# Placement of the first-layer feed-forward matmuls and their Gelu within the attention schedule of the tensor and scalar engines

A Trainium2 kernel in raw Bass, reviewed for correctness before it was run.

## The reference

~~~python
import numpy as np
import jax
import jax.numpy as jnp
def _softmax(x, axis=-1):
    return jax.nn.softmax(x, axis=axis)
def _gelu(x):
    return jax.nn.gelu(x, approximate=True)
def _silu(x):
    return jax.nn.silu(x)
def _sigmoid(x):
    return jax.nn.sigmoid(x)
def _layernorm(x, axis=-1, eps=1e-05):
    m = jnp.mean(x, axis=axis, keepdims=True)
    v = jnp.var(x, axis=axis, keepdims=True)
    return (x - m) / jnp.sqrt(v + eps)
def _scatter_add(tgt, idx, src, axis=0):
    return tgt.at[idx].add(src)
def _segment_sum(src, seg, n):
    return jax.ops.segment_sum(src, seg, n)
kernel_name = 'mk_hybrid_d1_jaxref_r8_73b810'
def setup_inputs(seed: int=0):
    np.random.seed(seed)
    _w = jnp.asarray
    def _L0_attn_a_setup():
        import math
        import jax, jax.numpy as jnp
        import numpy as np
        L, D, H, F = (4, 128, 16, 512)
        HD = D // H
        EPS = 1e-05
        def get_alibi_slopes(num_heads):
            closest = 2 ** math.floor(math.log2(num_heads))
            base = 2 ** (-2 ** (-(math.log2(closest) - 3)))
            slopes = base ** np.arange(1, closest + 1)
            if closest != num_heads:
                extra_base = 2 ** (-2 ** (-(math.log2(2 * closest) - 3)))
                extra = extra_base ** np.arange(1, 2 * (num_heads - closest) + 1, 2)
                slopes = np.concatenate([slopes, extra])
            return jnp.asarray(slopes, dtype=jnp.float32)
        def build_mask(num_heads, T):
            pos = jnp.arange(T)
            dist = pos[None, :] - pos[:, None]
            alibi = get_alibi_slopes(num_heads)[:, None, None] * dist[None]
            causal = jnp.where(dist > 0, -jnp.inf, 0.0).astype(jnp.float32)
            return causal[None] + alibi
        def layer_norm(x, w, b):
            mu = jnp.mean(x, axis=-1, keepdims=True)
            var = jnp.mean(jnp.square(x - mu), axis=-1, keepdims=True)
            return (x - mu) * jax.lax.rsqrt(var + EPS) * w + b
        def mha(x, mask, Wi, bi, Wo, bo):
            B, T, _ = x.shape
            qkv = x @ Wi.T + bi
            q, k, v = jnp.split(qkv, 3, axis=-1)
            q = q.reshape(B, T, H, HD).transpose(0, 2, 1, 3)
            k = k.reshape(B, T, H, HD).transpose(0, 2, 1, 3)
            v = v.reshape(B, T, H, HD).transpose(0, 2, 1, 3)
            scores = jnp.einsum('bhqd,bhkd->bhqk', q, k) / math.sqrt(HD)
            scores = scores + mask[None]
            attn = jax.nn.softmax(scores, axis=-1)
            out = jnp.einsum('bhqk,bhkd->bhqd', attn, v)
            out = out.transpose(0, 2, 1, 3).reshape(B, T, D)
            return out @ Wo.T + bo
        key = jax.random.key(seed)
        ks = jax.random.split(key, 13)
        s = 0.02
        inp = {'x': jax.random.normal(ks[0], (2, 256, D), dtype=jnp.float32), 'in_proj_w': jax.random.normal(ks[1], (L, 3 * D, D), dtype=jnp.float32) * s, 'in_proj_b': jnp.zeros((L, 3 * D), dtype=jnp.float32), 'out_proj_w': jax.random.normal(ks[2], (L, D, D), dtype=jnp.float32) * s, 'out_proj_b': jnp.zeros((L, D), dtype=jnp.float32), 'ffn1_w': jax.random.normal(ks[3], (L, F, D), dtype=jnp.float32) * s, 'ffn1_b': jnp.zeros((L, F), dtype=jnp.float32), 'ffn2_w': jax.random.normal(ks[4], (L, D, F), dtype=jnp.float32) * s, 'ffn2_b': jnp.zeros((L, D), dtype=jnp.float32), 'ln1_w': jnp.ones((L, D), dtype=jnp.float32), 'ln1_b': jnp.zeros((L, D), dtype=jnp.float32), 'ln2_w': jnp.ones((L, D), dtype=jnp.float32), 'ln2_b': jnp.zeros((L, D), dtype=jnp.float32), 'final_w': jnp.ones((D,), dtype=jnp.float32), 'final_b': jnp.zeros((D,), dtype=jnp.float32)}
        return inp
    _L0_attn_a_in = _L0_attn_a_setup()
    def _L0_attn_b_setup():
        import jax, jax.numpy as jnp
        import numpy as np
        D_MODEL = 128
        NUM_HEADS = 16
        D_K = D_MODEL // NUM_HEADS
        ROPE_THETA = 10000.0
        MAX_SEQ_LEN = 256
        def _rope_tables():
            dim_index = jnp.arange(D_K // 2, dtype=jnp.float32)
            pos = jnp.arange(MAX_SEQ_LEN, dtype=jnp.float32)
            theta_inv = ROPE_THETA ** (-2.0 * dim_index / D_K)
            ang = pos[:, None] * theta_inv[None, :]
            return (jnp.sin(ang), jnp.cos(ang))
        def _apply_rope(x, positions, sin, cos):
            s = sin[positions]
            c = cos[positions]
            x_even = x[..., ::2]
            x_odd = x[..., 1::2]
            y_even = x_even * c - x_odd * s
            y_odd = x_even * s + x_odd * c
            y = jnp.stack([y_even, y_odd], axis=-1)
            return y.reshape(x.shape)
        key = jax.random.key(seed)
        k0, k1, k2, k3, k4 = jax.random.split(key, 5)
        std = np.sqrt(2.0 / (D_MODEL + D_MODEL))
        in_features = jax.random.normal(k0, (2, 256, D_MODEL), dtype=jnp.float32)
        W_q = jax.random.normal(k1, (D_MODEL, D_MODEL), dtype=jnp.float32) * std
        W_k = jax.random.normal(k2, (D_MODEL, D_MODEL), dtype=jnp.float32) * std
        W_v = jax.random.normal(k3, (D_MODEL, D_MODEL), dtype=jnp.float32) * std
        W_o = jax.random.normal(k4, (D_MODEL, D_MODEL), dtype=jnp.float32) * std
        return {'in_features': in_features, 'W_q': W_q, 'W_k': W_k, 'W_v': W_v, 'W_o': W_o}
    _L0_attn_b_in = _L0_attn_b_setup()
    def _L0_ffn_setup():
        import jax, jax.numpy as jnp
        import numpy as np
        import math
        MAX_NORM = 0.95
        CURVATURE = 1.0
        TOP_K = 2
        EPS = 1e-07
        def _project_to_ball(x):
            norm = jnp.clip(jnp.linalg.norm(x, axis=-1, keepdims=True), EPS, None)
            scale = jnp.where(norm > MAX_NORM, MAX_NORM / norm, jnp.ones_like(norm))
            return x * scale
        key = jax.random.key(seed)
        ks = jax.random.split(key, 8)
        B, N, D, E, F = (2, 256, 128, 8, 512)
        x = jax.random.normal(ks[0], (B, N, D), dtype=jnp.float32)
        c = jax.random.normal(ks[1], (E, D), dtype=jnp.float32)
        centroids = c / jnp.linalg.norm(c, axis=-1, keepdims=True) * 0.5
        Wp = jax.random.normal(ks[2], (D, D), dtype=jnp.float32) * 0.02
        bp = jnp.zeros((D,), dtype=jnp.float32)
        W1 = jax.random.normal(ks[3], (E, D, F), dtype=jnp.float32) * 0.02
        b1 = jnp.zeros((E, F), dtype=jnp.float32)
        W2 = jax.random.normal(ks[4], (E, F, D), dtype=jnp.float32) * 0.02
        b2 = jnp.zeros((E, D), dtype=jnp.float32)
        return {'x': x, 'centroids': centroids, 'Wp': Wp, 'bp': bp, 'W1': W1, 'b1': b1, 'W2': W2, 'b2': b2}
    _L0_ffn_in = _L0_ffn_setup()
    _d = {'L0_attn_a_x': _L0_attn_a_in['x'], 'L0_attn_a_in_proj_w': _L0_attn_a_in['in_proj_w'], 'L0_attn_a_in_proj_b': _L0_attn_a_in['in_proj_b'], 'L0_attn_a_out_proj_w': _L0_attn_a_in['out_proj_w'], 'L0_attn_a_out_proj_b': _L0_attn_a_in['out_proj_b'], 'L0_attn_a_ffn1_w': _L0_attn_a_in['ffn1_w'], 'L0_attn_a_ffn1_b': _L0_attn_a_in['ffn1_b'], 'L0_attn_a_ffn2_w': _L0_attn_a_in['ffn2_w'], 'L0_attn_a_ffn2_b': _L0_attn_a_in['ffn2_b'], 'L0_attn_a_ln1_w': _L0_attn_a_in['ln1_w'], 'L0_attn_a_ln1_b': _L0_attn_a_in['ln1_b'], 'L0_attn_a_ln2_w': _L0_attn_a_in['ln2_w'], 'L0_attn_a_ln2_b': _L0_attn_a_in['ln2_b'], 'L0_attn_a_final_w': _L0_attn_a_in['final_w'], 'L0_attn_a_final_b': _L0_attn_a_in['final_b'], 'L0_attn_b_W_q': _L0_attn_b_in['W_q'], 'L0_attn_b_W_k': _L0_attn_b_in['W_k'], 'L0_attn_b_W_v': _L0_attn_b_in['W_v'], 'L0_attn_b_W_o': _L0_attn_b_in['W_o'], 'L0_ffn_centroids': _L0_ffn_in['centroids'], 'L0_ffn_Wp': _L0_ffn_in['Wp'], 'L0_ffn_bp': _L0_ffn_in['bp'], 'L0_ffn_W1': _L0_ffn_in['W1'], 'L0_ffn_b1': _L0_ffn_in['b1'], 'L0_ffn_W2': _L0_ffn_in['W2'], 'L0_ffn_b2': _L0_ffn_in['b2']}
    _x0 = _d['L0_attn_a_x']
    _d['L0_attn_a_x'] = jax.random.normal(jax.random.fold_in(jax.random.key(seed), 1), (8, 512, 128), dtype=_x0.dtype)
    del _x0
    return _d
def reference(L0_attn_a_x, L0_attn_a_in_proj_w, L0_attn_a_in_proj_b, L0_attn_a_out_proj_w, L0_attn_a_out_proj_b, L0_attn_a_ffn1_w, L0_attn_a_ffn1_b, L0_attn_a_ffn2_w, L0_attn_a_ffn2_b, L0_attn_a_ln1_w, L0_attn_a_ln1_b, L0_attn_a_ln2_w, L0_attn_a_ln2_b, L0_attn_a_final_w, L0_attn_a_final_b, L0_attn_b_W_q, L0_attn_b_W_k, L0_attn_b_W_v, L0_attn_b_W_o, L0_ffn_centroids, L0_ffn_Wp, L0_ffn_bp, L0_ffn_W1, L0_ffn_b1, L0_ffn_W2, L0_ffn_b2):
    def _L0_attn_a_ref(x, in_proj_w, in_proj_b, out_proj_w, out_proj_b, ffn1_w, ffn1_b, ffn2_w, ffn2_b, ln1_w, ln1_b, ln2_w, ln2_b, final_w, final_b):
        import math
        import jax, jax.numpy as jnp
        import numpy as np
        L, D, H, F = (4, 128, 16, 512)
        HD = D // H
        EPS = 1e-05
        def get_alibi_slopes(num_heads):
            closest = 2 ** math.floor(math.log2(num_heads))
            base = 2 ** (-2 ** (-(math.log2(closest) - 3)))
            slopes = base ** np.arange(1, closest + 1)
            if closest != num_heads:
                extra_base = 2 ** (-2 ** (-(math.log2(2 * closest) - 3)))
                extra = extra_base ** np.arange(1, 2 * (num_heads - closest) + 1, 2)
                slopes = np.concatenate([slopes, extra])
            return jnp.asarray(slopes, dtype=jnp.float32)
        def build_mask(num_heads, T):
            pos = jnp.arange(T)
            dist = pos[None, :] - pos[:, None]
            alibi = get_alibi_slopes(num_heads)[:, None, None] * dist[None]
            causal = jnp.where(dist > 0, -jnp.inf, 0.0).astype(jnp.float32)
            return causal[None] + alibi
        def layer_norm(x, w, b):
            mu = jnp.mean(x, axis=-1, keepdims=True)
            var = jnp.mean(jnp.square(x - mu), axis=-1, keepdims=True)
            return (x - mu) * jax.lax.rsqrt(var + EPS) * w + b
        def mha(x, mask, Wi, bi, Wo, bo):
            B, T, _ = x.shape
            qkv = x @ Wi.T + bi
            q, k, v = jnp.split(qkv, 3, axis=-1)
            q = q.reshape(B, T, H, HD).transpose(0, 2, 1, 3)
            k = k.reshape(B, T, H, HD).transpose(0, 2, 1, 3)
            v = v.reshape(B, T, H, HD).transpose(0, 2, 1, 3)
            scores = jnp.einsum('bhqd,bhkd->bhqk', q, k) / math.sqrt(HD)
            scores = scores + mask[None]
            attn = jax.nn.softmax(scores, axis=-1)
            out = jnp.einsum('bhqk,bhkd->bhqd', attn, v)
            out = out.transpose(0, 2, 1, 3).reshape(B, T, D)
            return out @ Wo.T + bo
        T = x.shape[1]
        mask = build_mask(H, T)
        for i in range(L):
            xn = layer_norm(x, ln1_w[i], ln1_b[i])
            x = x + mha(xn, mask, in_proj_w[i], in_proj_b[i], out_proj_w[i], out_proj_b[i])
            xn = layer_norm(x, ln2_w[i], ln2_b[i])
            h = jax.nn.gelu(xn @ ffn1_w[i].T + ffn1_b[i], approximate=False)
            x = x + (h @ ffn2_w[i].T + ffn2_b[i])
        return layer_norm(x, final_w, final_b)
    def _L0_attn_b_ref(in_features, W_q, W_k, W_v, W_o):
        import jax, jax.numpy as jnp
        import numpy as np
        D_MODEL = 128
        NUM_HEADS = 16
        D_K = D_MODEL // NUM_HEADS
        ROPE_THETA = 10000.0
        MAX_SEQ_LEN = 256
        def _rope_tables():
            dim_index = jnp.arange(D_K // 2, dtype=jnp.float32)
            pos = jnp.arange(MAX_SEQ_LEN, dtype=jnp.float32)
            theta_inv = ROPE_THETA ** (-2.0 * dim_index / D_K)
            ang = pos[:, None] * theta_inv[None, :]
            return (jnp.sin(ang), jnp.cos(ang))
        def _apply_rope(x, positions, sin, cos):
            s = sin[positions]
            c = cos[positions]
            x_even = x[..., ::2]
            x_odd = x[..., 1::2]
            y_even = x_even * c - x_odd * s
            y_odd = x_even * s + x_odd * c
            y = jnp.stack([y_even, y_odd], axis=-1)
            return y.reshape(x.shape)
        B, S, _ = in_features.shape
        sin, cos = _rope_tables()
        positions = jnp.arange(S)
        def proj(W):
            y = jnp.einsum('bsd,od->bso', in_features, W)
            return y.reshape(B, S, NUM_HEADS, D_K).transpose(0, 2, 1, 3)
        Q = _apply_rope(proj(W_q), positions, sin, cos)
        K = _apply_rope(proj(W_k), positions, sin, cos)
        V = proj(W_v)
        scores = jnp.einsum('bhnd,bhmd->bhnm', Q, K) / jnp.sqrt(jnp.float32(D_K))
        causal = jnp.tril(jnp.ones((S, S), dtype=bool))
        scores = jnp.where(causal[None, None], scores, -jnp.inf)
        attn = jax.nn.softmax(scores, axis=-1)
        head = jnp.einsum('bhnm,bhmd->bhnd', attn, V)
        head = head.transpose(0, 2, 1, 3).reshape(B, S, D_MODEL)
        return jnp.einsum('bso,do->bsd', head, W_o.T.T) if False else jnp.einsum('bsi,oi->bso', head, W_o)
    def _L0_ffn_ref(x, centroids, Wp, bp, W1, b1, W2, b2):
        import jax, jax.numpy as jnp
        import numpy as np
        import math
        MAX_NORM = 0.95
        CURVATURE = 1.0
        TOP_K = 2
        EPS = 1e-07
        def _project_to_ball(x):
            norm = jnp.clip(jnp.linalg.norm(x, axis=-1, keepdims=True), EPS, None)
            scale = jnp.where(norm > MAX_NORM, MAX_NORM / norm, jnp.ones_like(norm))
            return x * scale
        B, N, D = x.shape
        E = centroids.shape[0]
        x_hyper = _project_to_ball(x @ Wp + bp)
        c_proj = _project_to_ball(centroids)
        x_norm_sq = jnp.sum(x_hyper * x_hyper, axis=-1)
        c_norm_sq = jnp.sum(c_proj * c_proj, axis=-1)
        x_norm_sq = jnp.clip(x_norm_sq, None, 0.99)
        c_norm_sq = jnp.clip(c_norm_sq, None, 0.99)
        dot = jnp.einsum('bnd,ed->bne', x_hyper, c_proj)
        diff_sq = jnp.maximum(x_norm_sq[..., None] + c_norm_sq - 2.0 * dot, 0.0)
        denom = (1.0 - x_norm_sq)[..., None] * (1.0 - c_norm_sq) + EPS
        arg = jnp.clip(1.0 + 2.0 * diff_sq / denom, 1.0 + EPS, None)
        dist = jnp.arccosh(arg)
        routing_logits = -dist / math.sqrt(CURVATURE)
        top_v, top_i = jax.lax.top_k(routing_logits, TOP_K)
        top_w = jax.nn.softmax(top_v, axis=-1)
        comb = jnp.sum(jax.nn.one_hot(top_i, E, dtype=x.dtype) * top_w[..., None], axis=2)
        h = jax.nn.gelu(jnp.einsum('bnd,edf->bnef', x, W1) + b1, approximate=False)
        y = jnp.einsum('bnef,efd->bned', h, W2) + b2
        out = jnp.einsum('bne,bned->bnd', comb, y)
        return out
    x = L0_attn_a_x
    x = x + _L0_attn_a_ref(_layernorm(x, axis=-1), L0_attn_a_in_proj_w, L0_attn_a_in_proj_b, L0_attn_a_out_proj_w, L0_attn_a_out_proj_b, L0_attn_a_ffn1_w, L0_attn_a_ffn1_b, L0_attn_a_ffn2_w, L0_attn_a_ffn2_b, L0_attn_a_ln1_w, L0_attn_a_ln1_b, L0_attn_a_ln2_w, L0_attn_a_ln2_b, L0_attn_a_final_w, L0_attn_a_final_b)
    x = x + _L0_ffn_ref(_layernorm(x, axis=-1), L0_ffn_centroids, L0_ffn_Wp, L0_ffn_bp, L0_ffn_W1, L0_ffn_b1, L0_ffn_W2, L0_ffn_b2)
    x = x + _L0_attn_b_ref(_layernorm(x, axis=-1), L0_attn_b_W_q, L0_attn_b_W_k, L0_attn_b_W_v, L0_attn_b_W_o)
    x = x + _L0_ffn_ref(_layernorm(x, axis=-1), L0_ffn_centroids, L0_ffn_Wp, L0_ffn_bp, L0_ffn_W1, L0_ffn_b1, L0_ffn_W2, L0_ffn_b2)
    return x
_drawn_inputs = setup_inputs
def setup_inputs(seed=0):
    import zlib
    import numpy as np
    out = dict(_drawn_inputs(seed))
    spreads = {'L0_attn_a_in_proj_b': (0.0, 0.267),
     'L0_attn_a_out_proj_b': (0.0, 0.1),
     'L0_attn_a_ffn1_b': (0.0, 0.1),
     'L0_attn_a_ffn2_b': (0.0, 0.1),
     'L0_attn_a_ln1_w': (1.0, 0.6),
     'L0_attn_a_ln1_b': (0.0, 0.8),
     'L0_attn_a_ln2_w': (1.0, 0.6),
     'L0_attn_a_ln2_b': (0.0, 0.8),
     'L0_attn_a_final_w': (1.0, 0.2),
     'L0_attn_a_final_b': (0.0, 0.1),
     'L0_ffn_bp': (0.0, 0.1),
     'L0_ffn_b1': (0.0, 0.441),
     'L0_ffn_b2': (0.0, 0.1)}
    factors = {'L0_attn_a_in_proj_w': 2.745}
    for name, (base, spread) in spreads.items():
        noise = np.random.default_rng([zlib.crc32(name.encode()), seed]).standard_normal(out[name].shape)
        drawn = base * np.exp(spread * noise) if base else spread * noise
        out[name] = jnp.asarray(drawn.astype(out[name].dtype))
    for name, factor in factors.items():
        out[name] = (out[name] * factor).astype(out[name].dtype)
    return out
~~~

## The kernel before

This version passed the check below.

Parts that the change does not touch are left out, as marked.

~~~python
import math
from contextlib import ExitStack
import numpy as np
import concourse.bass as bass
from concourse import mybir
F32 = mybir.dt.float32
BF16 = mybir.dt.bfloat16
ALU = mybir.AluOpType
ACT = mybir.ActivationFunctionType
AX = mybir.AxisListType
P = 128
D = 128
T = 512
TT = T // P
JOBS = 8
H, HD = 16, 8
LAYERS = 4
FT = 4
E = 8
EPS = 1e-5
NEG = -3.0e38
SHIFT = 24.0
N_CONST = 21
ONES_PAIR = float(np.array([0x3F803F80], np.uint32).view(np.float32)[0])
NPART = 3
ROW_ALIBI = NPART * NPART * HD
N_ALIBI = 12
ROW_MAX = 96
ROWS = ROW_MAX + NPART
LOADS = 2 * NPART
PAIRS = H // 2
QUADS = H // 4
CPP = 5
CHUNKS = PAIRS * CPP
CPQ = 2 * CPP
HCOLS = 1536
PCOLS = 1280
SKEW = 2 * CPP
AP_QKV, AP_BV, AP_COL, AP_N = 0, 384, 512, 516
FP_W1, FP_W2, FP_B2, FP_WO, FP_BO, FP_COL, FP_N = 0, 512, 1024, 1152, 1280, 1408, 1414
BP_N = 6 * D
MP_C, MP_WP, MP_BP, MP_B1, MP_N = 0, 8, 136, 137, 137 + 32
STREAMS = (6, 2)
GROUPS = len(STREAMS)
TILE = 256
CAPS = tuple(n * T for n in STREAMS)
GTILES = tuple((2 * n + E * (TILE - 1)) // TILE for n in CAPS)
GROWS = tuple(E * n + (k - 2 * n // TILE) * TILE for n, k in zip(CAPS, GTILES))
GBASE = (0, GROWS[0])
ETILES = sum(GTILES)
WN = 2 * FT * P + FT + D
DEEP = 6
CLEAR = N_ALIBI * H * T // D
CLEARS = -(-sum(GROWS) // CLEAR)
TAIL_LEAD, TAIL_RATE = 4, 1.5
SPREAD = (6, 9, 11, 14, 16, 18, 22, 25)
HEAD_LAG = 13
def _plain(eng):
    eng.get_value_cache().nocache = True
def hybrid_kernel(nc, x, apack, fpack, final, bpack, mpack, b2e, w1e, w2e,
                  alibi, rope, out, part_scr):
    ctx = ExitStack()
    with ctx:
        def sb(name, shape, dt=F32):
            return ctx.enter_context(nc.sbuf_tensor(name, shape, dt))
        def sem(name):
            return ctx.enter_context(nc.semaphore(name))
# ... lines 68 to 92 left out
        QS = [sb(f"QS{i}", [P, H, T], BF16) for i in range(2)]
        KS = [sb(f"KS{i}", [P, H, T], BF16) for i in range(2)]
        V = [sb(f"V{i}", [P, TT, H, HD + 1]) for i in range(4)]
        big = sb("big", [P, 12288])
        Pq = [big[:, n * 4 * HCOLS:(n + 1) * 4 * HCOLS].rearrange("p (h c) -> p h c", h=4) for n in range(2)]
        WX = WN + 2 * D
# ... lines 99 to 117 left out
        OT = sb("OT", [P, QUADS, T])
# ... lines 119 to 125 left out
        R = sb("R", [P, TT, E + 1])
# ... lines 127 to 151 left out
        x_rows = nc.dram_tensor("x_rows", [sum(GROWS), D], F32, kind="Internal").ap()
        e_pack = nc.dram_tensor("e_pack", [E, P, WN], F32, kind="Internal").ap()
        y_rows = nc.dram_tensor("y_rows", [sum(GROWS), D], F32, kind="Internal").ap()
        bank = [ctx.enter_context(nc.psum_tensor(f"bank{i}", [P, T], F32)) for i in range(8)]
# ... lines 156 to 279 left out
        A_CHUNKS = [[(0, 0, 3)], [(0, 0, 2), (0, 384, 0)], [(1, 0, 3)], [(1, 0, 2), (1, 384, 0)],
                    [(0, 0, 1), (1, 256, 1)]]
        B_CHUNKS = [[(0, 0, 0)], [(0, 0, 1), (0, 384, 3)], [(1, 0, 0)], [(1, 0, 1), (1, 384, 3)],
                    [(0, 0, 2), (1, 256, 2)]]
        KT_COL = [0, 512, 1024, 896]
# ... lines 285 to 317 left out
        ROPE_EACH = 4
        ENC = LAYERS * JOBS
        CLEARED = ENC - JOBS + 2
# ... lines 321 to 329 left out
        LN_B = JOBS + ENC
        XT_B = ENC
# ... lines 332 to 339 left out
        ROUTE = ENC - JOBS
        COMBINE_FROM, COMBINE_EVERY = (HEAD_LAG - 2, 7), 6
        COMBINE = {4: (-2, 25), 5: (-2, 35), 6: (-1, 10), 7: (-1, 20)}
        COMBINE_BESIDE = 4
        @block.tensor
        def _(pe):
# ... lines 346 to 393 left out
            def attention(base, jobs, rope_job):
# ... lines 395 to 402 left out
                def project(b, j, k):
                    if k == 0:
                        pe.wait_ge(xnT_ready, b + j + 1)
                        if j % 4 == 0:
                            pe.wait_ge(apack_loaded, 4 * (b + j) + 16)
                    else:
                        pe.wait_ge(qk_ready, 2 * (b + j) + 1)
                    mm(bankF[:], ap_sb[:, k * D:(k + 1) * D], xnT[:], start=True, stop=True).then_inc(proj_ready, 1)
                def project_rope(b, j, k):
                    if k == 0:
                        pe.wait_ge(xnT_ready, XT_B + j + 1)
                    else:
                        pe.wait_ge(rproj_used, ROPE_EACH * j + k)
                    mm(bankF[:], bp_sb[:, k * D:(k + 1) * D], xnT[:], start=True, stop=True).then_inc(rproj_ready, 1)
                def project_v(b, j):
                    if rope_job:
                        pe.wait_ge(rproj_used, ROPE_EACH * (j + 1))
                        wv = bp_sb[:, 4 * D:5 * D]
                    else:
                        pe.wait_ge(qk_ready, 2 * (b + j) + 2)
                        wv = ap_sb[:, 2 * D:3 * D]
                    for t in range(TT):
                        last = mm(bankF[:, t * D:(t + 1) * D], xnT[:, t * P:(t + 1) * P], wv, start=True, stop=True)
                    last.then_inc(proj_ready, 1)
                def pass_a(b, j, c):
                    pair, k = divmod(c, CPP)
                    if c % CPQ == 0:
                        pe.wait_ge(stack_loaded[pair // 2], LOADS * 16 * (b + j + 1))
                    if c == 0:
                        if j > 0:
                            pe.wait_ge(a_used, CHUNKS * (b + j))
                        elif rope_job:
                            pe.wait_ge(ey_added, ETILES)
                    elif j > 0 or c >= 3:
                        pe.wait_ge(a_used, CHUNKS * (b + j) + c - 2)
                    Q, K, bk = QS[j % 2], KS[j % 2], bankA[c % 3]
                    for n, (h, col, t) in enumerate(A_CHUNKS[k]):
                        hh, w = 2 * pair + h, (t + 1) * P
                        mm(bk[:, col:col + w], Q[0:ROW_MAX, hh, t * P:(t + 1) * P], K[0:ROW_MAX, hh, 0:w],
                           start=True, stop=False)
                        last = mm(bk[:, col + w - P:col + w], ident_b[:], mask_a[:], start=False, stop=True)
                    last.then_inc(a_ready, 1)
                def pass_b(b, j, c):
                    pair, k = divmod(c, CPP)
                    if c == 0:
                        pe.wait_ge(m_loaded, 48 * (b + j + 1))
                    if j > 0 or c >= 2:
                        pe.wait_ge(exp_done, CHUNKS * (b + j) + c - 1)
                    Q, K, bk = QS[j % 2], KS[j % 2], bankB[c % 2]
                    for n, (h, col, t) in enumerate(B_CHUNKS[k]):
                        hh, w = 2 * pair + h, T - t * P
                        last = mm(bk[:, col:col + w], K[0:ROWS, hh, t * P:(t + 1) * P], Q[0:ROWS, hh, t * P:T],
                           start=(n == 0 or b + j < CLEARED), stop=(b + j < CLEARED))
                    if b + j >= CLEARED:
                        tiles_of_rows = bk[:].rearrange("p (n c) -> p n c", c=P)
                        blocks = tiles_of_rows[:, 0:TT:(4, 3, 4, 3, 2)[k], :]
                        last = mm(blocks, ident_b[:], mask_b[:].unsqueeze(1).broadcast_to([P, 2 if k in (1, 3, 4) else 1, P]),
                                  start=False, stop=True)
                    last.then_inc(b_ready, 1)
                def pv(b, j, g, tiles_of_keys):
                    if tiles_of_keys[0] == 0:
                        if b + j < CLEARED:
                            pe.wait_ge(future_cleared, 4 * (QUADS * (b + j) + g + 1))
                        else:
                            pe.wait_ge(exp_done, CHUNKS * (b + j) + CPQ * (g + 1))
                        if g == 0:
                            pe.wait_ge(v_ready, b + j + 1)
                        if j > 0 or g > 0:
                            pe.wait_ge(ot_done, QUADS * (b + j) + g)
                    for kt in tiles_of_keys:
                        for h in range(4):
                            last = mm(bankPV[32 * h:32 * h + HD + 1, kt * P:T], V[j % 4][:, kt, 4 * g + h, :],
                                      Pq[g % 2][:, h, KT_COL[kt]:KT_COL[kt] + T - kt * P],
                                      start=(kt == 0), stop=(kt == TT - 1))
                    if kt == TT - 1:
                        last.then_inc(pv_done, 1)
                def ot_transposes(b, j, t):
                    if t == 0:
                        pe.wait_ge(ot_done, QUADS * (b + j + 1))
                        if rope_job and j > 0:
                            pe.wait_ge(slots_ready, JOBS + j)
                            if last_of_group(j - 1):
                                pe.wait_ge(table_step, 12 * group(JOBS + j - 1) + 1)
                        if j > 0:
                            pe.wait_ge(x_added if rope_job else f_added, 2 * (b + j) - 1)
                    else:
                        pe.wait_ge(norm_done, TT * (b + j) + t)
                    for g in range(QUADS):
                        last = nc.tensor.transpose(bankR[:, g * P:(g + 1) * P], OT[:, g, t * P:(t + 1) * P], ident[:])
                    last.then_inc(otT_ready, 1)
                def attn_transposes(b, j):
                    pe.wait_ge(norm_done, TT * (b + j + 1))
                    for t in range(TT):
                        last = nc.tensor.transpose(bankR[:, t * P:(t + 1) * P], attn[:, t, :], ident[:])
                    last.then_inc(attnT_made, 1)
                def out_project(b, j):
                    pe.wait_ge(attnT_ready, b + j + 1)
                    if not rope_job and j % 4 == 0:
                        pe.wait_ge(fpack_loaded, 4 * (b + j) + 16)
                    wo = bp_sb[:, 5 * D:6 * D] if rope_job else fp_sb[:, FP_WO:FP_WO + D]
                    for t in range(TT):
                        last = mm(bankR[:, t * D:(t + 1) * D], attnT[:, t * P:(t + 1) * P], wo, start=True, stop=True)
                    last.then_inc(o_ready, 1)
                def max_transposes(b, j):
                    pe.wait_ge(mparts_ready, b + j + 1)
                    if j >= 2 and not rope_job:
                        pe.wait_ge(gelu_done, FT * (b + j - 1))
                    else:
                        pe.wait_ge(v_ready, b + min(j + 1, jobs - 1) + 1)
                    for t in range(TT):
                        last = nc.tensor.transpose(mT_ps[:, t * P:(t + 1) * P],
                                                   mparts[:, t, :], ident_b[:])
                    last.then_inc(mT_made, 1)
                def ffn_xt(b, j):
                    if j > ROUTE:
                        pe.wait_ge(route_step, 18 * (j - ROUTE - 1) + 1)
                    transposes(fxn_ready, b + j, fxt_ready)
                def ffn_up(b, j, ft):
                    if ft == 0:
                        pe.wait_ge(fxnT_ready, b + j + 1)
                    if ft >= 2:
                        pe.wait_ge(gelu_done, FT * (b + j) + ft - 1)
                    mm(bankG[ft][:], fp_sb[:, FP_W1 + ft * P:FP_W1 + (ft + 1) * P], xnT[:],
                       start=True, stop=True).then_inc(h_ready, 1)
                def ffn_down(b, j, t):
                    if t == 0:
                        pe.wait_ge(gelu_done, FT * (b + j + 1))
                        if j > ROUTE:
                            pe.wait_ge(slot_step, 3 * (j - ROUTE - 1) + 1)
                            if last_of_group(j - ROUTE - 1):
                                pe.wait_ge(table_step, 12 * group(j - ROUTE - 1) + 1)
                    for ft in range(FT):
                        last = mm(bankR[:, t * D:(t + 1) * D], fhT[:, ft, t * P:(t + 1) * P],
                                  fp_sb[:, FP_W2 + ft * D:FP_W2 + (ft + 1) * D],
                                  start=(ft == 0), stop=(ft == FT - 1))
                    if t == TT - 1:
                        last.then_inc(y_ready, 1)
                extras = [(xt, 2, (0, 1))]
                if rope_job:
                    extras += [(lambda b, j, k=k: project_rope(b, j, k), 2, (3 + 2 * k, 1)) for k in range(4)]
                    extras += [(project_v, 2, (12, 1))]
                else:
                    extras += [(lambda b, j, k=k: project(b, j, k), 2, (4 + 3 * k, 1)) for k in range(2)]
                    extras += [(project_v, 2, (10, 1))]
                if not rope_job:
                    extras += [(lambda b, j, ft=ft: ffn_up(b, j, ft), -1, ((26, 1), (27, 1), (30, 0), (30, 0))[ft])
                               for ft in range(FT)]
                second = ((22, 1), (23, 1), (25, 1)) if rope_job else ((30, 0),) * 3
                third = ((32, 1), (33, 1), (34, 1)) if rope_job else ((33, 1), (34, 1), (35, 1))
                for g, rel, at in ((0, 0, ((14, 1), (18, 1), (19, 1))), (1, 0, second), (2, 0, third)):
                    for n, kts in enumerate(((0,), (1,), (2, 3))):
                        extras += [(lambda b, j, g=g, kts=kts: pv(b, j, g, kts), rel, at[n])]
                for n, kts in enumerate(((0,), (1,), (2, 3))):
                    extras += [(lambda b, j, kts=kts: pv(b, j, 3, kts) if b + j < CLEARED else None, -1, (2 + n, 1)),
                               (lambda b, j, kts=kts: pv(b, j, 3, kts) if b + j >= CLEARED else None, -1, (1 + n, 1))]
                extras += [(lambda b, j, t=t: ot_transposes(b, j, t), -1, (7 + 2 * t, 1)) for t in range(TT)]
                extras += [(attn_transposes, -1, (15, 1)), (out_project, -1, (17, 1)), (max_transposes, 1, (31 if rope_job else 34, 1))]
                if not rope_job:
                    extras += [(ffn_xt, -1, (24, 1))]
                    extras += [(lambda b, j, t=t: ffn_down(b, j, t), -1, (35 + t, 1)) for t in range(TT)]
                if rope_job:
                    route = ((route_transposes, -1, 22), (route_project, -1, 23), (route_dots, -1, 25), (route_ranks, -2, 3))
                    extras += [(lambda b, j, what=what: what(JOBS + j), rel, (pos, 1)) for what, rel, pos in route]
                else:
                    route = ((route_transposes, 17), (route_project, 19), (route_dots, 22), (route_ranks, 33))
                    extras += [(lambda b, j, what=what: what(j - ROUTE) if j >= ROUTE else None, -2, (pos, 1))
                               for what, pos in route]
                return lambda i, pos: position(base, i, pos, jobs, pass_a, pass_b, extras)
            def rows_to_columns(round_, i):
                n = round_ * ETILES + i
                pe.wait_ge(w_loaded[i % DEEP], 2 * 16 * (slot_loads(round_, i % DEEP) + i // DEEP + 1))
                if i == 0:
                    jobs = ENC + round_ * JOBS
                    pe.wait_ge(a_used, CHUNKS * jobs)
                    pe.wait_ge(exp_done, CHUNKS * jobs)
                if n >= 1:
                    pe.wait_ge(exT_ready, n)
                for h in range(2):
                    last = nc.tensor.transpose(bankX[:, h * P:(h + 1) * P], xrows[i % DEEP][:, h, :], ident[:])
                last.then_inc(ex_ready, 1)
            def up(round_, i):
                n = round_ * ETILES + i
                pe.wait_ge(exT_ready, n + 1)
                for ft in range(FT):
                    if n >= 1 and ft % 2 == 0:
                        pe.wait_ge(egelu_done, FT * (n - 1) + ft + 2)
                    mm(bankH[ft // 2][:, (ft % 2) * TILE:(ft % 2 + 1) * TILE], W1[i % DEEP][:, ft * P:(ft + 1) * P],
                       xcols[n % 2], start=True, stop=True).then_inc(eh_ready, 1)
            def down(round_, i):
                n = round_ * ETILES + i
                pe.wait_ge(egelu_done, FT * (n + 1))
                if n >= 2:
                    pe.wait_ge(ey_added, n - 1)
                for h in range(2):
                    for ft in range(FT):
                        last = mm(bankY[n % 2][:, h * D:(h + 1) * D], hT[n % 2][:, ft, h * P:(h + 1) * P],
                                  W2[i % DEEP][:, ft, :], start=(ft == 0), stop=(ft == FT - 1))
                last.then_inc(ey_ready, 1)
            def tile(round_, i, half_tile):
                if half_tile == 0:
                    if i == 0:
                        rows_to_columns(round_, 0)
                    up(round_, i)
                    if i + 1 < ETILES:
                        rows_to_columns(round_, i + 1)
                else:
                    if i >= 1:
                        down(round_, i - 1)
                    if i == ETILES - 1:
                        down(round_, i)
            pe.wait_ge(const_done, N_CONST)
            pe.wait_ge(pv_clear, 1)
            pe.wait_ge(load_const, 16 * 3)
            pe.wait_ge(c_step, 1)
            mm(bankR[:, 0:E], ones_square, cn[:, 0, :], start=True, stop=True).then_inc(c_made, 1)
            order(attention(0, ENC, False), attention(ENC, JOBS, True), tile, lambda round_, q: None)
        @block.scalar
        def _(act):
            A = nc.scalar.activation
            def route_columns(S):
                act.wait_ge(rxt_made, S + 1)
                A(xnT2[:], bankT[S // JOBS][:], ACT.Copy).then_inc(rxnT_ready, 1)
            def route_squares(S):
                act.wait_ge(xp_ready, S + 1)
                bk = bankT[S // JOBS]
                A(xpT, bk[:], ACT.Identity, bias=mp_sb[:, MP_BP:MP_BP + 1]).then_inc(xpT_ready, 1)
                A(sqT[S // JOBS], bk[:], ACT.Square, bias=mp_sb[:, MP_BP:MP_BP + 1]).then_inc(xpT_ready, 1)
            def attention(base, jobs, rope_job):
                def xnt(b, j):
                    act.wait_ge(xt_ready, (XT_B + j if rope_job else b + j) + 1)
                    if not rope_job and j % 4 == 0:
                        act.wait_ge(apack_loaded, 4 * (b + j) + 16)
                    if rope_job:
                        A(xnT[:], bankF[:], ACT.Copy).then_inc(xnT_ready, 1)
                    else:
                        A(xnT[:], bankF[:], ACT.Identity, bias=ap_sb[:, AP_COL + 1:AP_COL + 2],
                          scale=ap_sb[:, AP_COL:AP_COL + 1]).then_inc(xnT_ready, 1)
                def evac_qk(b, j, k):
                    if k == 0 and j % 4 == 0:
                        A(bqs[:], ap_sb[:, AP_COL + 2:AP_COL + 3], ACT.Copy, scale=1.0 / math.sqrt(HD)).then_inc(bqs_ready, 4)
                        act.wait_ge(bqs_ready, b + j + 4)
                    act.wait_ge(proj_ready, 3 * (b + j) + k + 1)
                    if k == 0 and j >= 1:
                        act.wait_ge(p3_ready, 2 * (b + j))
                    if k == 0:
                        A(qk[:, 0, :], bankF[:], ACT.Identity, bias=bqs[:], scale=1.0 / math.sqrt(HD)).then_inc(qk_ready, 1)
                    else:
                        A(qk[:, 1, :], bankF[:], ACT.Identity,
                          bias=ap_sb[:, AP_COL + 3:AP_COL + 4]).then_inc(qk_ready, 1)
                def exps(b, j, c):
                    pair, k = divmod(c, CPP)
                    g = pair // 2
                    if c % CPQ == 0 and (j > 0 or g >= 2):
                        act.wait_ge(pv_done, QUADS * (b + j) + g - 1)
                    if c == 0 and j == 0 and rope_job:
                        for n in range(3):
                            act.wait_ge(y_stored[n], 16 * len(range(n, ETILES, 3)))
                    act.wait_ge(b_ready, CHUNKS * (b + j) + c + 1)
                    bk = bankB[c % 2]
                    h0 = 2 * (pair % 2)
                    if k < 4:
                        dst = Pq[g % 2][:, h0 + k // 2, (k % 2) * T:(k % 2) * T + T]
                        src = bk[:]
                    else:
                        dst = Pq[g % 2][:, h0:h0 + 2, 2 * T:PCOLS]
                        src = bk[:].rearrange("p (h c) -> p h c", h=2)
                    A(dst, src, ACT.Exp).then_inc(exp_done, 1)
                def evac_ot(b, j, g):
                    act.wait_ge(pv_done, QUADS * (b + j) + g + 1)
                    if g == 0 and j > 0:
                        act.wait_ge(otT_ready, TT * (b + j))
                    A(OT[:, g, :], bankPV[:], ACT.Copy).then_inc(ot_done, 1)
                def evac_attn(b, j):
                    act.wait_ge(attnT_made, b + j + 1)
                    A(attnT[:], bankR[:], ACT.Copy).then_inc(attnT_ready, 1)
                extras = [(xnt, 2, (1, 1))]
                if not rope_job:
                    extras += [(lambda b, j, k=k: evac_qk(b, j, k), 2, (5 + 3 * k, 0)) for k in range(2)]
                extras += [(lambda b, j: evac_ot(b, j, 3) if b + j >= CLEARED else None, -1, (4, 1)),
                           (lambda b, j: evac_ot(b, j, 3) if b + j < CLEARED else None, -1, (5, 1))]
                extras += [(lambda b, j, g=g, at=at: evac_ot(b, j, g), 0, (at, 1)) for g, at in enumerate((20, 26 if rope_job else 30, 35 if rope_job else 36))]
                extras += [(evac_attn, -1, (15, 1))]
                def ffn_x(b, j):
                    act.wait_ge(fxt_ready, b + j + 1)
                    A(xnT[:], bankF[:], ACT.Identity, bias=fp_sb[:, FP_COL + 1:FP_COL + 2],
                      scale=fp_sb[:, FP_COL:FP_COL + 1]).then_inc(fxnT_ready, 1)
                def ffn_gelu(b, j):
                    if j >= 1:
                        act.wait_ge(y_ready, b + j)
                    for ft in range(FT):
                        act.wait_ge(h_ready, FT * (b + j) + ft + 1)
                        A(fhT[:, ft, :], bankG[ft][:], ACT.Gelu,
                          bias=fp_sb[:, FP_COL + 2 + ft:FP_COL + 3 + ft]).then_inc(gelu_done, 1)
                if not rope_job:
                    extras += [(ffn_x, -1, (25, 1)), (ffn_gelu, -1, (27, 1))]
                if rope_job:
                    route = ((route_columns, 22), (route_squares, 24))
                    extras += [(lambda b, j, what=what: what(JOBS + j), -1, (pos, 1)) for what, pos in route]
                else:
                    route = ((route_columns, 18), (route_squares, 20))
                    extras += [(lambda b, j, what=what: what(j - ROUTE) if j >= ROUTE else None, -2, (pos, 1))
                               for what, pos in route]
                return lambda i, pos: position(base, i, pos, jobs, None, exps, extras)
            act.wait_ge(const_done, N_CONST)
            act.wait_ge(load_const, 16 * 3)
            def columns(round_, i):
                n = round_ * ETILES + i
                if i == 0:
                    act.wait_ge(pv_done, QUADS * (ENC + round_ * JOBS))
                act.wait_ge(ex_ready, n + 1)
                A(xcols[n % 2], bankX[:, 0:TILE], ACT.Copy).then_inc(exT_ready, 1)
            def tile(round_, i, half_tile):
                n = round_ * ETILES + i
                if half_tile:
                    if i + 1 < ETILES:
                        columns(round_, i + 1)
                    return
                if i == 0:
                    columns(round_, 0)
                if n >= 2:
                    act.wait_ge(ey_ready, n - 1)
                for ft in range(FT):
                    if ft % 2 == 0:
                        act.wait_ge(eh_ready, FT * n + ft + 2)
                    A(hT[n % 2][:, ft, :], bankH[ft // 2][:, (ft % 2) * TILE:(ft % 2 + 1) * TILE], ACT.Gelu,
                      bias=B1[i % DEEP][:, ft:ft + 1]).then_inc(egelu_done, 1)
            order(attention(0, ENC, False), attention(ENC, JOBS, True), tile, lambda round_, q: None)
        @block.vector
        def _(dve):
            v = nc.vector
            def ln_stats(n, J, steps=ln_step):
                ch = Chain(dve, steps, n, 3)
                for t in range(TT):
                    last = v.bn_stats(stats[:, t, :], tile1(xs, J, t))
                ch.link(last)
                v.tensor_copy(spare[:, 0:1], half[:, 0:1])
                for t in range(TT):
                    last = v.bn_aggr(mv[:, t, :], stats[:, t, :])
                ch.link(last)
                ch.link(v.tensor_scalar(veps[:], mv[:, :, 1], EPS, None, ALU.add), wait=False)
                ch.end()
            def ln_apply(n, J, power=rstd_ready, done=xn_ready, in_place=False):
                dve.wait_ge(power, n + 1)
                for t in range(TT):
                    row = tile1(xs, J, t)
                    last = v.tensor_scalar(row if in_place else xn[:, t, :], row, mv[:, t, 0:1], rstd[:, t:t + 1],
                                           ALU.subtract, ALU.mult)
                last.then_inc(done, 1)
            def route_stats(n, M):
                ch = Chain(dve, rln_step, n, 3)
                for t in range(TT):
                    last = v.bn_stats(rstats[:, t, :], xs[:, M * TT + t, :])
                ch.link(last)
                for t in range(TT):
                    last = v.bn_aggr(rmv[:, t, :], rstats[:, t, :])
                ch.link(last)
                ch.link(v.tensor_scalar(rveps[:], rmv[:, :, 1], EPS, None, ALU.add), wait=False)
                ch.end()
            def final_apply(M):
                dve.wait_ge(rrstd_ready, 2 * M + 1)
                for t in range(TT):
                    row = xs[:, M * TT + t, :]
                    last = v.tensor_scalar(row, row, rmv[:, t, 0:1], rrstd[:, t:t + 1], ALU.subtract, ALU.mult)
                last.then_inc(rfin_step, 1)
            def expert_apply(S, n):
                M = S % JOBS
                dve.wait_ge(rrstd_ready, n + 1)
                if S >= 2:
                    dve.wait_ge(x_scattered[S % 2], 16 * 2 * TT * (S // 2))
                if S >= JOBS and M < 2:
                    dve.wait_ge(combined, JOBS)
                for t in range(TT):
                    last = v.tensor_scalar(xnR[:, S % 2, t, :], xs[:, M * TT + t, :], rmv[:, t, 0:1], rrstd[:, t:t + 1],
                                           ALU.subtract, ALU.mult)
                last.then_inc(rxn_ready, 1)
            n2, nrm, sc, xn2, omx, mn, t1_, t2_, ra, rb, i1, i2 = (s4[:, i, :] for i in range(12))
            dot, t1, a, ap1, ss, am1, oh1, oh2, den, pick = (s8[:, i, :, :] for i in range(10))
            def b8(x):
                return x.unsqueeze(2).broadcast_to([P, TT, E])
            def row8(x):
                return x.unsqueeze(1).broadcast_to([P, TT, E])
            def distances(S):
                ch = Chain(dve, route_step, S, 18)
                dve.wait_ge(r_ready, S + 1)
                bk = bankT[S // JOBS]
                ch.link(v.tensor_copy(R[:], bk[:, 0:64].rearrange("p (t c) -> p t c", t=TT)[:, :, 0:E + 1]))
                ch.link(v.tensor_copy(n2, R[:, :, E]), wait=False)
            def distances_2(S):
                ch = Chain(dve, route_step, S, 18, 2)
                dve.wait_ge(route_pow, 2 * S + 1)
                ch.link(v.tensor_scalar(nrm, nrm, 1e-7, None, ALU.max))
                ch.link(v.reciprocal(sc, nrm))
                ch.link(v.tensor_scalar(sc, sc, 0.95, 1.0, ALU.mult, ALU.min))
                ch.link(v.tensor_tensor(xn2, n2, sc, ALU.mult))
                ch.link(v.tensor_tensor(xn2, xn2, sc, ALU.mult))
                ch.link(v.tensor_scalar(xn2, xn2, 0.99, None, ALU.min))
                v.tensor_scalar(omx, xn2, -1.0, 1.0, ALU.mult, ALU.add)
                ch.link(v.tensor_tensor(dot, R[:, :, 0:E], b8(sc), ALU.mult))
                ch.link(v.scalar_tensor_tensor(out=t1, in0=dot, scalar=-2.0, in1=row8(cn[:, 2, :]),
                                               op0=ALU.mult, op1=ALU.add))
            def distances_3(S):
                ch = Chain(dve, route_step, S, 18, 10)
                ch.link(v.tensor_tensor(t1, t1, b8(xn2), ALU.add))
                ch.link(v.tensor_tensor(den, b8(omx), row8(cn[:, 1, :]), ALU.mult))
                ch.link(v.tensor_scalar(den, den, 1e-7, None, ALU.add))
                v.tensor_scalar(t1, t1, 0.0, 2.0, ALU.max, ALU.mult)
                ch.link(v.reciprocal(den, den))
                ch.link(v.tensor_tensor(a, t1, den, ALU.mult))
                ch.link(v.tensor_scalar(a, a, 1.0, 1.0 + 1e-7, ALU.add, ALU.max))
                v.tensor_scalar(ap1, a, 1.0, None, ALU.add)
                ch.link(v.tensor_scalar(am1, a, -1.0, None, ALU.add))
                ch.link(v.tensor_tensor(ss, am1, ap1, ALU.mult), wait=False)
                ch.end()
            def first_least(ch, x, least, index, one_hot):
                ch.link(v.tensor_reduce(least, x, axis=AX.X, op=ALU.min))
                ch.link(v.tensor_tensor(pick, x, b8(least), ALU.is_equal))
                ch.link(v.tensor_tensor(pick, pick, iota_e[:], ALU.mult))
                ch.link(v.tensor_reduce(index, pick, axis=AX.X, op=ALU.min))
                ch.link(v.tensor_tensor(one_hot, iota_e[:], b8(index), ALU.is_equal))
            def nearest(S):
                ch = Chain(dve, pick_step, S, 15)
                first_least(ch, a, mn, i1, oh1)
                ch.link(v.scalar_tensor_tensor(out=ap1, in0=oh1, scalar=3.0e38, in1=a, op0=ALU.mult, op1=ALU.add))
            def nearest_2(S):
                ch = Chain(dve, pick_step, S, 15, 6)
                first_least(ch, ap1, mn, i2, oh2)
                if S >= 1:
                    dve.wait_ge(rank_made, S)
                ch.link(v.tensor_tensor(sel_b[:], oh1, oh2, ALU.add))
                sums = sel_b[:].rearrange("p t e -> p e t")
                if first_of_group(S):
                    ch.link(v.tensor_reduce(selsum[:], sums, axis=AX.X, op=ALU.add))
                else:
                    v.tensor_reduce(t1[:, 0, :], sums, axis=AX.X, op=ALU.add).then_inc(sum_step, 1)
                    dve.wait_ge(sum_step, S - S // JOBS * GROUPS - (S % JOBS > STREAMS[0]))
                    ch.link(v.tensor_tensor(selsum[:], selsum[:], t1[:, 0, :], ALU.add))
                v.tensor_copy(selsum_b[:, S % 2, :], selsum[:]).then_inc(sel_ready, 1)
            def picked(S):
                ch = Chain(dve, pick_step, S, 15, 13)
                both = s8[:, 6:8, :, :]
# ... lines 843 to 899 left out
            def route_layernorm(S):
                M = S % JOBS
# ... lines 902 to 912 left out
            def combine(S):
                M = S % JOBS
# ... lines 915 to 1321 left out
        def _(sp):
# ... lines 1323 to 1330 left out
            def attention(base, jobs, rope_job):
# ... lines 1332 to 1382 left out
                def residual(b, j):
                    if j >= ROUTE:
                        M = j - ROUTE
# ... lines 1386 to 1444 left out
def kernel(**inputs):
# ... lines 1446 to 1492 left out
    C, S = cos[dim // 2], sin[dim // 2] * np.where(dim % 2 == 0, -1, 1)[:, None].astype(f)
# ... lines 1494 to 1499 left out
    args = [nc.dram_tensor(k, v.shape, F32, kind="ExternalInput").ap() for k, v in arrays.items()]
    out = nc.dram_tensor("out_x", [JOBS, T, D], F32, kind="ExternalOutput").ap()
    part_scr = nc.dram_tensor("part_scr", [2, 2, NPART, P, T], BF16, kind="Internal").ap()
# ... lines 1503 to 1506 left out
~~~

## The change

The kernel threads the feed-forward block of the previous job through the attention chunks of the current one. Numbered positions tell each engine where in its in-order program an extra piece belongs. This version places the four `ffn_up` matmuls at positions 27, 28, 31 and 31, and the scalar engine's `ffn_gelu` at 28. The aim is to give the attention chunks more room before the feed-forward work takes the tensor engine, with the arithmetic and all semaphores left alone.

~~~diff
--- before.py
+++ after.py
@@ -544,9 +544,9 @@
                 else:
                     extras += [(lambda b, j, k=k: project(b, j, k), 2, (4 + 3 * k, 1)) for k in range(2)]
                     extras += [(project_v, 2, (10, 1))]
                 if not rope_job:
-                    extras += [(lambda b, j, ft=ft: ffn_up(b, j, ft), -1, ((26, 1), (27, 1), (30, 0), (30, 0))[ft])
+                    extras += [(lambda b, j, ft=ft: ffn_up(b, j, ft), -1, ((27, 0), (28, 0), (31, 0), (31, 0))[ft])
                                for ft in range(FT)]
                 second = ((22, 1), (23, 1), (25, 1)) if rope_job else ((30, 0),) * 3
                 third = ((32, 1), (33, 1), (34, 1)) if rope_job else ((33, 1), (34, 1), (35, 1))
                 for g, rel, at in ((0, 0, ((14, 1), (18, 1), (19, 1))), (1, 0, second), (2, 0, third)):
@@ -693,9 +693,9 @@
                         act.wait_ge(h_ready, FT * (b + j) + ft + 1)
                         A(fhT[:, ft, :], bankG[ft][:], ACT.Gelu,
                           bias=fp_sb[:, FP_COL + 2 + ft:FP_COL + 3 + ft]).then_inc(gelu_done, 1)
                 if not rope_job:
-                    extras += [(ffn_x, -1, (25, 1)), (ffn_gelu, -1, (27, 1))]
+                    extras += [(ffn_x, -1, (25, 1)), (ffn_gelu, -1, (28, 0))]
                 if rope_job:
                     route = ((route_columns, 22), (route_squares, 24))
                     extras += [(lambda b, j, what=what: what(JOBS + j), -1, (pos, 1)) for what, pos in route]
                 else:
~~~

## The check

The check is the build for the chip, then a run in the instruction-level simulator with its race detector on. The run must end, and the outputs must be finite and agree with the reference within bounds. The ways it can end:

A. it passes
B. a data race: two accesses to the same memory (SBUF, PSUM or DRAM) that nothing orders, a PSUM bank conflict among them
C. a semaphore race: a wait that different increments can meet, or an increment or clear that is not ordered with a wait and can change what the wait sees
D. deadlock or hang: instructions wait on each other for ever, whether the build finds the cycle, the simulator stops, or the run times out
E. NaN or inf turns up in an output or on the way
F. wrong values: finite, but they differ from the reference by more than the check allows
G. a read of memory that was never written or still holds another tile's data, or an access out of bounds
H. the build refuses the kernel: no space, an operand or instruction that the hardware rules do not allow, or a check of the builder such as low-precision accumulation
I. the chip stops the program with an error

## The review, before the run

The change alters only program order on PE and ACT. No increment count, wait value, shape or dtype changes, so the main risk is a cycle between two in-order queues.

**Semantics of a position.** `position(...)` itself is not shown. PE calls it with `pass_a, pass_b` and ACT with `None, exps`, so `exps` chunk c sits in ACT's program where `pass_b` chunk c sits in PE's. The version that passed fits flag 0 being before that position's `pass_b`/`exps` and flag 1 after it.

**Who waits for whom.**
- `pass_b` waits `exp_done >= CHUNKS * (b + j) + c - 1`. Chunk c therefore needs `exps` 0 to c-2 finished, because `bankB[c % 2]` has only two banks.
- `ffn_gelu` is one block on ACT. For each of the four `ft` it waits `h_ready >= FT * (b + j) + ft + 1`, so ACT does not pass it until PE has issued all four `ffn_up`.
- `ffn_up` with `ft >= 2` waits `gelu_done >= FT * (b + j) + ft - 1`, because the `bankG` banks are reused. Gelu 0 and 1 supply this from inside the same block.

**Before.** Gelu at (27, 1) lies between `exps` 27 and `exps` 28. `ffn_up` 2 and 3 at (30, 0) lie after `pass_b` 29 and before `pass_b` 30. `pass_b` 29 needs `exp_done` of 28 within the job, which is chunks 0 to 27 and all ahead of the Gelu. PE reaches both matmuls and ACT goes on. There was no slack left.

**After.** Gelu at (28, 0) is still between `exps` 27 and `exps` 28, so ACT's order is effectively unchanged. `ffn_up` 0 at (27, 0) and 1 at (28, 0) keep their place relative to `pass_b`. `ffn_up` 2 and 3 at (31, 0) now come after `pass_b` 30.

Take i = 1, attention job 1 and feed-forward job 0:
1. PE issues `ffn_up` 0 and 1, then `pass_b` 28 and 29. Chunk 29 needs `exps` 27, which is done.
2. ACT runs Gelu 0 and 1, bringing `gelu_done` to 2, then waits `h_ready >= 3`.
3. PE reaches `pass_b` 30 and waits `exp_done >= 40 + 29 = 69`. `exps` 28 of job 1 has not run, so `exp_done` stands at 40 + 28 = 68.
4. `exps` 28 is behind the Gelu on ACT. The third `h_ready` is behind `pass_b` 30 on PE. Neither can move.

Reading flag 0 as after the chunk does not help. Gelu would follow `exps` 28 while `ffn_up` 2 would follow `pass_b` 31, which needs `exps` 29. The distance from 28 to 31 exceeds what two B banks allow under either reading. No other engine can supply `exp_done` or `h_ready`; each is raised only by these instructions.

**Checked and found safe.**
- Group-1 `pv` at (30, 0) now precedes `ffn_up` 2 and 3. Its waits (`future_cleared` or `exp_done` of 20, and `ot_done` of group 0) do not depend on the Gelu.
- `exps` 30 needs `pv_done` of group 1, still issued at (30, 0).
- `max_transposes` waits `gelu_done >= FT * (b + j - 1)` at (34, 1), still after the matmuls.
- `ffn_down` waits `gelu_done >= FT * (b + j + 1)` from position 35, so its order against `fhT` is intact.
- `ffn_x` at (25, 1) still precedes the first `ffn_up`, which waits `fxnT_ready`.
- Bank reuse in `bankG` keeps its `gelu_done` guard, so no new unordered access appears before the stall.
- Numerics, layouts, allocation and initialisation are unchanged.

The least trusted place is `((27, 0), (28, 0), (31, 0), (31, 0))[ft]` against `(ffn_gelu, -1, (28, 0))`. The remaining doubt is the unseen body of `position`.

A 5%, B 2%, C 1%, D 90%, E 0.5%, F 0.5%, G 0.5%, H 0.5%, I 0%.

Forecast: D

## The result

The version deadlocked.

~~~text
DeadlockException: Deadlock detected!
simulate(): machine quiescent with 69 timeline(s) still parked — deadlock:
  core 0 I-20244: parked on SemWait { wait: SyncWait { sync_type: semaphore, id: 159, ant_name: Some("h_ready"), wait_mode: sem_ge_imm, wait_value: Some(3), wait_reg: None }, receive_overhead_ns: 8 }
  core 0 I-20246: parked on DeviceAcquire { device: Engine { engine: Activation, component: WAIT_STAGE }, role: OTHER, parts: DeviceParts { mask: 65535, mode: 0 } }
  core 0 I-20248: parked on DeviceAcquire { device: Engine { engine: Activation, component: WAIT_STAGE }, role: OTHER, parts: DeviceParts { mask: 65535, mode: 0 } }
  core 0 I-20250: parked on DeviceAcquire { device: Engine { engine: Activation, component: WAIT_STAGE }, role: OTHER, parts: DeviceParts { mask: 65535, mode: 0 } }
  core 0 I-20252: parked on DeviceAcquire { device: Engine { engine: Activation, component: WAIT_STAGE }, role: OTHER, parts: DeviceParts { mask: 65535, mode: 0 } }
  core 0 I-25997: parked on SemWait { wait: SyncWait { sync_type: semaphore, id: 140, ant_name: Some("a_ready"), wait_mode: sem_ge_imm, wait_value: Some(122), wait_reg: None }, receive_overhead_ns: 7 }
  core 0 I-25999: parked on DeviceAcquire { device: Engine { engine: DVE, component: WAIT_STAGE }, role: OTHER, parts: DeviceParts { mask: 65535, mode: 0 } }
  core 0 I-26001: parked on DeviceAcquire { device: Engine { engine: DVE, component: WAIT_STAGE }, role: OTHER, parts: DeviceParts { mask: 65535, mode: 0 } }
  core 0 I-26002: parked on DeviceAcquire { device: Engine { engine: DVE, component: WAIT_STAGE }, role: OTHER, parts: DeviceParts { mask: 65535, mode: 0 } }
  core 0 I-26003: parked on DeviceAcquire { device: Engine { engine: DVE, component: WAIT_STAGE }, role: OTHER, parts: DeviceParts { mask: 65535, mode: 0 } }
  core 0 I-26004: parked on DeviceAcquire { device: Engine { engine: DVE, component: WAIT_STAGE }, role: OTHER, parts: DeviceParts { mask: 65535, mode: 0 } }
  core 0 I-26005: parked on DeviceAcquire { device: Engine { engine: DVE, component: WAIT_STAGE }, role: OTHER, parts: DeviceParts { mask: 65535, mode: 0 } }
  core 0 I-26007: parked on DeviceAcquire { device: Engine { engine: DVE, component: WAIT_STAGE }, role: OTHER, parts: DeviceParts { mask: 65535, mode: 0 } }
  core 0 I-26008: parked on DeviceAcquire { device: Engine { engine: DVE, component: WAIT_STAGE }, role: OTHER, parts: DeviceParts { mask: 65535, mode: 0 } }
  core 0 I-26013: parked on DeviceAcquire { device: Engine { engine: DVE, component: IS
~~~

## The repair

A later version passed the same check. Against the failing version:

~~~diff
--- before.py
+++ after.py
@@ -539,19 +539,19 @@
                         last.then_inc(y_ready, 1)
                 extras = [(xt, 2, (0, 1))]
                 if rope_job:
                     extras += [(lambda b, j, k=k: project_rope(b, j, k), 2, (3 + 2 * k, 1)) for k in range(4)]
                     extras += [(project_v, 2, (12, 1))]
                 else:
                     extras += [(lambda b, j, k=k: project(b, j, k), 2, (4 + 3 * k, 1)) for k in range(2)]
                     extras += [(project_v, 2, (10, 1))]
                 if not rope_job:
-                    extras += [(lambda b, j, ft=ft: ffn_up(b, j, ft), -1, ((27, 0), (28, 0), (31, 0), (31, 0))[ft])
+                    extras += [(lambda b, j, ft=ft: ffn_up(b, j, ft), -1, ((26, 1), (27, 1), (29, 1), (30, 1))[ft])
                                for ft in range(FT)]
                 second = ((22, 1), (23, 1), (25, 1)) if rope_job else ((30, 0),) * 3
                 third = ((32, 1), (33, 1), (34, 1)) if rope_job else ((33, 1), (34, 1), (35, 1))
                 for g, rel, at in ((0, 0, ((14, 1), (18, 1), (19, 1))), (1, 0, second), (2, 0, third)):
                     for n, kts in enumerate(((0,), (1,), (2, 3))):
                         extras += [(lambda b, j, g=g, kts=kts: pv(b, j, g, kts), rel, at[n])]
                 for n, kts in enumerate(((0,), (1,), (2, 3))):
                     extras += [(lambda b, j, kts=kts: pv(b, j, 3, kts) if b + j < CLEARED else None, -1, (2 + n, 1)),
                                (lambda b, j, kts=kts: pv(b, j, 3, kts) if b + j >= CLEARED else None, -1, (1 + n, 1))]
@@ -680,27 +680,28 @@
                     extras += [(lambda b, j, k=k: evac_qk(b, j, k), 2, (5 + 3 * k, 0)) for k in range(2)]
                 extras += [(lambda b, j: evac_ot(b, j, 3) if b + j >= CLEARED else None, -1, (4, 1)),
                            (lambda b, j: evac_ot(b, j, 3) if b + j < CLEARED else None, -1, (5, 1))]
                 extras += [(lambda b, j, g=g, at=at: evac_ot(b, j, g), 0, (at, 1)) for g, at in enumerate((20, 26 if rope_job else 30, 35 if rope_job else 36))]
                 extras += [(evac_attn, -1, (15, 1))]
                 def ffn_x(b, j):
                     act.wait_ge(fxt_ready, b + j + 1)
                     A(xnT[:], bankF[:], ACT.Identity, bias=fp_sb[:, FP_COL + 1:FP_COL + 2],
                       scale=fp_sb[:, FP_COL:FP_COL + 1]).then_inc(fxnT_ready, 1)
-                def ffn_gelu(b, j):
-                    if j >= 1:
+                def ffn_gelu(b, j, k):
+                    if j >= 1 and k == 0:
                         act.wait_ge(y_ready, b + j)
-                    for ft in range(FT):
+                    for ft in (2 * k, 2 * k + 1):
                         act.wait_ge(h_ready, FT * (b + j) + ft + 1)
                         A(fhT[:, ft, :], bankG[ft][:], ACT.Gelu,
                           bias=fp_sb[:, FP_COL + 2 + ft:FP_COL + 3 + ft]).then_inc(gelu_done, 1)
                 if not rope_job:
-                    extras += [(ffn_x, -1, (25, 1)), (ffn_gelu, -1, (28, 0))]
+                    extras += [(ffn_x, -1, (25, 1)), (lambda b, j: ffn_gelu(b, j, 0), -1, (28, 0)),
+                               (lambda b, j: ffn_gelu(b, j, 1), -1, (31, 1))]
                 if rope_job:
                     route = ((route_columns, 22), (route_squares, 24))
                     extras += [(lambda b, j, what=what: what(JOBS + j), -1, (pos, 1)) for what, pos in route]
                 else:
                     route = ((route_columns, 18), (route_squares, 20))
                     extras += [(lambda b, j, what=what: what(j - ROUTE) if j >= ROUTE else None, -2, (pos, 1))
                                for what, pos in route]
                 return lambda i, pos: position(base, i, pos, jobs, None, exps, extras)
             act.wait_ge(const_done, N_CONST)
~~~

## Which parts matter

Each of these was run through the same check:

- only the part of the repair at lines 548 to 548 (from `extras += [(lambda b, j, ft=ft: ffn_up(b, j, ft), -1, ((27, 0), (28, 0`) of the failing version: deadlocked, as before
- the repair without its part at lines 548 to 548 (from `extras += [(lambda b, j, ft=ft: ffn_up(b, j, ft), -1, ((27, 0), (28, 0`) of the failing version: passed the check

## Why

**Order on the scalar engine (ACT).** `(ffn_gelu, -1, (28, 0))` places one block of four Gelus after `exps` 27 and before `exps` 28. The old `(27, 1)` gave the same order. Each Gelu waits `act.wait_ge(h_ready, FT * (b + j) + ft + 1)`, so `exps` 28 cannot start until all four `ffn_up` of that job are done.

**Order on the tensor engine (PE).** With `((27, 0), (28, 0), (31, 0), (31, 0))[ft]`, PE runs `ffn_up` 0 and 1, then `pass_b` 28, 29 and 30, and only then `ffn_up` 2 and 3. Before the change the last two stood at `(30, 0)`, ahead of `pass_b` 30.

**The cycle.** `h_ready` at value 3 means `FT * 0 + 2 + 1`: feed-forward job 0, `ft = 2`. With relative offset -1 that falls beside attention job 1.
1. ACT finishes `exps` 0 to 27 of job 1, so `exp_done` is 40 + 28 = 68. It then runs Gelu 0 and 1 and waits for `h_ready` 3.
2. PE reaches `pass_b` 30, which waits `exp_done >= CHUNKS * (b + j) + c - 1` = 40 + 30 - 1 = 69.
3. The 69th increment is `exps` 28, behind the Gelu block on ACT. The third `h_ready` is `ffn_up` 2, behind `pass_b` 30 on PE.

The tool names the ACT side: `ant_name: Some("h_ready")` with `wait_value: Some(3)`. The ACT instructions parked on `WAIT_STAGE` queue behind it. DVE, parked on `a_ready` 122, is a follower: in the code shown only PE's `pass_a` raises that semaphore, and PE has stopped. The printed list is cut off before any line that identifies PE's own wait, so step 2 comes from the code.

**What the repair does.** The cure is the split of `ffn_gelu`. `for ft in (2 * k, 2 * k + 1)` makes two halves, at `(28, 0)` and `(31, 1)`. Of the four matmuls the first half needs only `ffn_up` 0 and 1. With the PE positions of the failing version, `exps` 28 then runs, `exp_done` reaches 69, `pass_b` 30 goes, and `ffn_up` 2 and 3 follow with their `gelu_done` waits of 1 and 2 already met; the full repair puts `ffn_up` 2 ahead of `pass_b` 30. The second half stands after `exps` 31, when PE has issued both matmuls. The cycle is gone, not hidden.

The part runs decide this. The repair without its line 548 passed, so the failing PE positions are workable once the block is split. Line 548 alone deadlocked: it moves `ffn_up` 2 to `(29, 1)`, ahead of `pass_b` 30, but puts `ffn_up` 3 at `(30, 1)`, still behind it, and the undivided block still needs that matmul before `exps` 28. By the same arithmetic that run should have stopped at `h_ready` 4; its message is not shown. Line 548 is therefore placement only.

`if j >= 1 and k == 0` keeps the `y_ready` wait once per job after the first, ahead of the first write to `fhT`; it is not what breaks the cycle.

**Not settled.** The body of `position` is left out. That flag 0 means before the chunk and flag 1 after it is inferred, but all five outcomes shown (the earlier pass, the failure, the repair and the two part runs) agree with it. Putting the last two `ffn_up` back at `(30, 0)` with the Gelu block whole should also pass, since against `pass_b` and `exps` that is the earlier version's order; with the Gelu at `(28, 0)` this is not run.

## On a chip

The chip would hang as well: the ScalarE queue is strict FIFO and matmuls start in program order, as the Trainium skill's page "TensorE: Matmul & The Clock Gate" states, so neither engine can pass its blocked wait. The skill's page "Debugging Trainium Hangs" lists an unsatisfiable set of semaphore waits among the usual causes of a hang. This rests on those pages and the code; no run on a chip is shown.

## The review in hindsight

The review was right and named the mechanism. The deciding step was "PE reaches `pass_b` 30 and waits `exp_done >= 40 + 29 = 69`. `exps` 28 of job 1 has not run, so `exp_done` stands at 40 + 28 = 68." It followed from writing both programs in order and counting the two-chunk distance set by `bankB[c % 2]`. The predicted third `h_ready` is the value 3 in the tool's message.

Its remark "There was no slack left" was borne out too: with line 548 alone, only `ffn_up` 3 falls behind `pass_b` 30, and that version still deadlocked.

The doubt over flag 0 could have been narrowed further. With the two flags swapped, the earlier version would have had the Gelu before `exps` 27 and `ffn_up` 2 after `pass_b` 30, which needs `exps` 28. That would have deadlocked, yet it passed.

## What to carry to other kernels

When a change moves work within an in-order engine program, list the new order on every engine that shares a semaphore with it, then evaluate the waits between the old and the new place. A block on one engine that waits for several results must have all their producers ahead of the first instruction on the other engine that needs what stands behind the block. With two banks in rotation that distance is only two chunks, so a move by one chunk can close a cycle. Splitting the waiting block can open the cycle where moving the producers part of the way does not.
